# A change to a kernel

A Trainium2 kernel in raw Bass. Each change is traced through the code before it is run; then its result is given, and at the end why.

## The inputs

The reference program's inputs, by name, type and shape:

~~~text
x: float32 [96, 1024]
src: int32 [1632]
dst: int32 [1632]
edge_type_5: int32 [1632]
L0_gnn_edge_type_weights: float32 [4]
L0_gnn_wq: float32 [1024, 1024]
L0_gnn_bq: float32 [1024]
L0_gnn_wk: float32 [1024, 1024]
L0_gnn_bk: float32 [1024]
L0_gnn_wv: float32 [1024, 1024]
L0_gnn_bv: float32 [1024]
L0_gnn_wiq: float32 [1024, 1024]
L0_gnn_biq: float32 [1024]
L0_gnn_wik: float32 [1024, 1024]
L0_gnn_bik: float32 [1024]
L0_gnn_wiv: float32 [1024, 1024]
L0_gnn_biv: float32 [1024]
L0_gnn_wo: float32 [1024, 1024]
L0_gnn_bo: float32 [1024]
L1_gnn_W_self0: float32 [1024, 1024]
L1_gnn_W_neigh0: float32 [1024, 1024]
L1_gnn_b0: float32 [1024]
L1_gnn_W_self1: float32 [1024, 1024]
L1_gnn_W_neigh1: float32 [1024, 1024]
L1_gnn_b1: float32 [1024]
L2_gnn_W: float32 [1024, 1024]
L2_gnn_b: float32 [1024]
L3_gnn_W1: float32 [1024, 256]
L3_gnn_b1: float32 [256]
L3_gnn_W2: float32 [256, 1024]
L3_gnn_b2: float32 [1024]
~~~

## The kernel

This version passes the check below. Parts that the changes do not touch are left out, as marked.

~~~python
import concourse.bass as bass
from concourse import mybir
from contextlib import ExitStack
N, D, F = 96, 1024, 256
P = 128
KC = D // P
H, DH = 16, 64
NE, EC = 1632, 17
HB = D // 2
HC = KC // 2
TW = HC * N
SR, BR = 44, 76
LN_EPS = 1e-5
SCALE = 1.0 / DH ** 0.5
NO_EDGE = -1.0e30
TRI = 32768.0
UNITS, UNIT = 50, 2 * D
RAW, RING = 5, 10
Q, K, V, Q2, K2, V2, O, SAGE0, SAGE1, GCN2, GCN3A, GCN3B = range(12)
FIRST_UNIT = {Q: 0, K: 4, V: 8, Q2: 12, K2: 16, V2: 20, O: 24, SAGE0: 28, SAGE1: 36, GCN2: 44, GCN3A: 48, GCN3B: 49}
CHUNKS = 2 * UNITS
BY_DVE = 1
BEFORE = {i: 2 * u for i, u in FIRST_UNIT.items()}
EVENTS = [("h0T", 2), ("eqA", 2), ("eqB", 2), ("qT", 2), ("voids", 1), ("kT", 2), ("keyA", 2), ("keyB", 2),
          ("counts", 1), ("vT", 2), ("degrees", 1), ("q2T", 2), ("k2T", 2), ("scores0", 2), ("scores1", 2), ("probsT0", 2), ("probsT1", 2),
          ("headsT", 2), ("h1T", 2), ("mean1T", 2), ("rowsum", 1), ("hiddenT", 2), ("mean2T", 2), ("h2T", 2),
          ("h3T", 2), ("gT", 1)]
def bank_fills():
    count, out = [0] * 8, {}
    for t, (name, halves) in enumerate(EVENTS):
        for j in range(halves):
            b = 4 + 2 * (t % 2) + j
            count[b] += 1
            out[name, j] = (b, count[b])
    return out
FILL = bank_fills()
for _i in range(12):
    for _j in range(2):
        FILL[_i, _j] = (2 * (_i % 2) + _j, _i // 2 + 1)
WARM = {"h0T": 10, "eqA": 3, "h1T": 14, "hiddenT": 2, "h2T": 14, "h3T": 14}
PIECES = [(0, 5), (5, 9), (9, 13), (13, 17)]
ACT_HI = ["h0T", "qT", "kT", "vT", "headsT", "h1T", "mean1T", "hiddenT", "mean2T", "h2T", "h3T", "gT"]
HI_COUNT = {}
for _name in ACT_HI:
    for _j in range(1 if _name == "gT" else 2):
        HI_COUNT[_name, _j] = len(HI_COUNT) + 1
def gnn_kernel(nc, x_in, weights, biases, edges, edge_w, out):
    f32, f32r, bf16, i32 = mybir.dt.float32, mybir.dt.float32r, mybir.dt.bfloat16, mybir.dt.int32
    ALU, ACT, AX = mybir.AluOpType, mybir.ActivationFunctionType, mybir.AxisListType
    ctx = ExitStack()
    with ctx:
        def sb(name, shape, dt=f32):
            return ctx.enter_context(nc.sbuf_tensor(name, shape, dt))
        def sem(name):
            return ctx.enter_context(nc.semaphore(name))
        raw = sb("raw", [P, RAW, 2, D])
        w_hi = sb("w_hi", [P, RING, D], f32r)
        w_lo = sb("w_lo", [P, RING, D], f32r)
        x = sb("x", [N, D])
        h = sb("h", [N, D])
        ev = sb("ev", [N, 2, D])
        a_hi = sb("a_hi", [P, 3, KC, N], f32r)
        a_lo = sb("a_lo", [P, 3, KC, N], f32r)
        q2T = sb("q2T", [P, KC, N])
        k2T = sb("k2T", [P, KC, N])
        S = sb("S", [N, EC, N])
        PT = sb("PT", [N, EC, N])
# ... lines 68 to 78 left out
        ident = sb("ident", [N, N])
# ... lines 80 to 100 left out
        C = sb("C", [N, 2, N])
# ... lines 102 to 108 left out
        stats = sb("stats", [N, 2, 6])
# ... lines 110 to 116 left out
        psum = [ctx.enter_context(nc.psum_tensor(f"bank{b}", [P, HB], f32)) for b in range(8)]
# ... lines 118 to 121 left out
        hi_ready = sem("hi_ready")
        first_hi = sem("first_hi")
        ring_free = sem("ring_free")
        full = [sem(f"full{b}") for b in range(8)]
        drained = [sem(f"drained{b}") for b in range(8)]
        act_hi = sem("act_hi")
        centered = sem("centered")
        scaled = sem("scaled")
        eps_ready, var_ready, std_ready = sem("eps_ready"), sem("var_ready"), sem("std_ready")
        cleared, bias_hi, bias_lo = sem("cleared"), sem("bias_hi"), sem("bias_lo")
        warm_ready, sel_f_ready, sel_ready, ident_ready = sem("warm_ready"), sem("sel_f_ready"), sem("sel_ready"), sem("ident_ready")
        diag_ready, tri_ready, live_ready = sem("diag_ready"), sem("tri_ready"), sem("live_ready")
        onehots_ready, keys_ready = sem("onehots_ready"), sem("keys_ready")
        kind_ready, ew_ready, mask_ready = sem("kind_ready"), sem("ew_ready"), sem("mask_ready")
        mdeg_ready, sdeg_ready, dis_ready = sem("mdeg_ready"), sem("sdeg_ready"), sem("dis_ready")
        A1_ready, A23_ready = sem("A1_ready"), sem("A23_ready")
        max_ready, exp_ready, inverse_ready = sem("max_ready"), sem("exp_ready"), sem("inverse_ready")
        probs_ready = sem("probs_ready")
        pool_step, dve_step, act_step = sem("pool_step"), sem("dve_step"), sem("act_step")
        out_ready, stored = sem("out_ready"), sem("stored")
        def tcols(j):
            return slice(j * HC, (j + 1) * HC)
        def hcols(j):
            return slice(j * HB, (j + 1) * HB)
        def tview(b, rows=P, k=HC):
            return psum[b][0:rows, 0:k * N].rearrange("p (c n) -> p c n", n=N)
        block = ctx.enter_context(nc.Block())
        @block.sync
        def _(sp):
            for j in range(2):
                sp.dma_start(x[:, hcols(j)], x_in[:, hcols(j)]).then_inc(x_loaded[j], 16)
            def load(u, r):
                sp.dma_start(raw[:, r, :, :].rearrange("p c n -> p (c n)"), weights[u]).then_inc(raw_loaded[r], 16)
            load(0, 0)
            sp.dma_start(edges_i[:, :, :], edges).then_inc(edges_loaded, 16)
            sp.wait_ge(cleared, 1)
            for p in (0, 32, 64):
                sp.dma_start(b_raw[p:p + 12, :], biases).then_inc(biases_loaded, 16)
            sp.dma_start(ew[:, :], edge_w.to_broadcast([N, 4])).then_inc(ew_loaded, 16)
            for r in range(1, RAW):
                load(r, r)
            with sp.Fori(1, UNITS // RAW) as turn:
                for r in range(RAW):
                    sp.wait_ge(raw_used[r], turn * 2)
                    load(turn * RAW + r, r)
            for j in range(2):
                sp.wait_ge(out_ready, j + 1)
                sp.dma_start(out[:, hcols(j)], x[:, hcols(j)]).then_inc(stored, 16)
            sp.wait_ge(stored, 32)
        @block.gpsimd
        def _(pool):
            steps = [0]
            def step(ins):
                steps[0] += 1
                ins.then_inc(pool_step, 1)
                pool.wait_ge(pool_step, steps[0])
            g = nc.gpsimd
            step(g.memset(ident[:, :], 0.0))
            g.affine_select(out=ident[:, :], in_=ident[:, :], compare_op=ALU.not_equal, fill=1.0, base=0,
                            pattern=[[-1, N]], channel_multiplier=1).then_inc(ident_ready, 1)
            step(g.memset(sel_f, 0.0))
# ... lines 183 to 250 left out
            for k, (cc, AT) in enumerate(((1, A2T), (0, A3T))):
# ... lines 252 to 254 left out
                g.tensor_scalar(AT[:, :], atmp[:, 2 * k + 1, :], dis[:, 1, 2 * N + by:2 * N + by + 1], 0.0,
                                ALU.mult, ALU.add).then_inc(A23_ready, 1)
        @block.scalar
        def _(act):
            a = nc.scalar
            steps, done = [0], [BY_DVE]
            def step(ins):
                steps[0] += 1
                ins.then_inc(act_step, 1)
                act.wait_ge(act_step, steps[0])
            def weights_hi(upto):
                while done[0] < min(upto, CHUNKS):
                    s = done[0]
                    u, c = divmod(s, 2)
                    if c == 0 or s == BY_DVE:
                        act.wait_ge(raw_loaded[u % RAW], 16 * (u // RAW + 1))
                    if s >= RING:
                        act.wait_ge(ring_free, s - RING + 1)
                    a.activation(w_hi[:, s % RING, :], raw[:, u % RAW, c, :], ACT.Copy).then_inc(hi_ready, 1)
                    done[0] += 1
            def wait_full(key):
                b, n = FILL[key]
                act.wait_ge(full[b], n)
                return b
            def copy_out(i, halves=(0, 1), func=ACT.Copy, cols=HB):
                for j in halves:
                    b = wait_full((i, j))
                    a.activation(ev[:, i % 2, j * HB:j * HB + cols], psum[b][0:N, 0:cols], func)\
                        .then_inc(drained[b], 1)
            def acts_hi(name, slot, halves=(0, 1), k=HC):
                for j in halves:
                    b = wait_full((name, j))
                    a.activation(a_hi[:, slot, j * HC:j * HC + k, :], tview(b, k=k), ACT.Copy).then_inc(act_hi, 1)
            def transposed_out(name, j, tile, scale=1.0):
                b = wait_full((name, j))
                a.activation(tile[:, tcols(j), :], tview(b), ACT.Copy, scale=scale).then_inc(drained[b], 1)
            def norm(layer):
                act.wait_ge(var_ready, layer + 1)
                a.activation(std[:, 0:1], mv[:, 1:2], ACT.Sqrt, bias=eps[:, :]).then_inc(std_ready, 1)
            act.wait_ge(eps_ready, 1)
            a.activation(early[:, :], eps[:, :], ACT.Sqrt)
            norm(0)
            act.wait_ge(sel_f_ready, 1)
            a.activation(sel[:, :, :], sel_f, ACT.Copy).then_inc(sel_ready, 1)
            acts_hi("h0T", 0, (0,))
            weights_hi(2)
            acts_hi("h0T", 0, (1,))
            weights_hi(3)
            act.wait_ge(biases_loaded, 48)
            a.activation(b_parts[:, :], b_raw, ACT.Copy).then_inc(bias_hi, 1)
            weights_hi(BEFORE[K] + 2)
            copy_out(Q)
            weights_hi(BEFORE[V] + 1)
            acts_hi("qT", 1)
            weights_hi(BEFORE[V] + 4)
            copy_out(K)
            weights_hi(BEFORE[Q2] + 3)
# ... lines 312 to 314 left out
            weights_hi(BEFORE[Q2] + 7)
            act.wait_ge(ew_loaded, 16)
            step(a.activation(ews[:, 0, :], ew[:, :], ACT.Abs))
            step(a.activation(ews[:, 1, :], ews[:, 0, :], ACT.Exp, scale=-1.0))
            step(a.activation(ews[:, 2, :], ews[:, 1, :], ACT.Ln, bias=1.0))
            weights_hi(BEFORE[K2] + 4)
            acts_hi("vT", 0)
            weights_hi(BEFORE[K2] + 5)
            copy_out(Q2)
            weights_hi(BEFORE[V2] + 4)
            transposed_out("q2T", 0, q2T, SCALE)
            transposed_out("q2T", 1, q2T, SCALE)
            weights_hi(BEFORE[V2] + 7)
            copy_out(K2)
            transposed_out("k2T", 0, k2T)
            weights_hi(BEFORE[V2] + 7)
            for p in range(4):
                b, _ = FILL[f"scores{p // 2}", p % 2]
                act.wait_ge(max_ready, p + 1)
                for c in range(4):
                    hh = 4 * p + c
                    a.activation(S[:, hh, :], psum[b][0:N, c * N:(c + 1) * N], ACT.Exp, bias=nmax[:, hh:hh + 1],
                                 accum_out=rsum[:, 0, hh:hh + 1]).then_inc(exp_ready if c < 3 else drained[b], 1)
                weights_hi(BEFORE[V2] + 8 + 2 * p)
            copy_out(V2, (0,))
            for p in (0, 2):
                b = wait_full((f"probsT{p // 2}", p % 2))
                a.activation(PT[:, 4 * p:4 * p + 4, :], tview(b, N), ACT.Copy).then_inc(drained[b], 1)
            acts_hi("headsT", 1)
            weights_hi(BEFORE[SAGE0] + 3)
            norm(1)
            weights_hi(BEFORE[SAGE0] + 4)
            acts_hi("h1T", 2)
            acts_hi("mean1T", 0)
            b, n = FILL["degrees", 0]
            act.wait_ge(drained[b], n)
            a.activation(dis[:, 0, :], deg[:, :], ACT.Sqrt).then_inc(sdeg_ready, 1)
            weights_hi(BEFORE[SAGE1] + 3)
            copy_out(SAGE0, (0,), ACT.Relu)
            weights_hi(BEFORE[SAGE1] + 3)
            acts_hi("hiddenT", 1)
            acts_hi("mean2T", 2)
            weights_hi(BEFORE[GCN2] + 3)
            norm(2)
            weights_hi(BEFORE[GCN2] + 4)
            acts_hi("h2T", 0)
            weights_hi(BEFORE[GCN3A] + 3)
            norm(3)
            acts_hi("h3T", 1)
            weights_hi(CHUNKS)
            copy_out(GCN3A, (0,), ACT.Relu, F)
            acts_hi("gT", 2, (0,), 2)
        @block.vector
        def _(dve):
            v = nc.vector
            steps, done = [0], [0]
            def step(ins):
                steps[0] += 1
                ins.then_inc(dve_step, 1)
                dve.wait_ge(dve_step, steps[0])
            def weights_lo(upto):
                while done[0] < min(upto, CHUNKS):
                    s = done[0]
                    u, c = divmod(s, 2)
                    if s < BY_DVE:
                        dve.wait_ge(first_hi, s + 1)
                    else:
                        dve.wait_ge(hi_ready, s - BY_DVE + 1)
                    v.tensor_tensor(w_lo[:, s % RING, :], raw[:, u % RAW, c, :], w_hi[:, s % RING, :].bitcast(f32),
                                    ALU.subtract).then_inc(raw_used[u % RAW], 1)
                    done[0] += 1
            def wait_full(key):
                b, n = FILL[key]
                dve.wait_ge(full[b], n)
                return b
            def copy_out(i, j):
                b = wait_full((i, j))
                v.tensor_copy(ev[:, i % 2, hcols(j)], psum[b][0:N, :]).then_inc(drained[b], 1)
            def acts_lo(name, slot, halves=(0, 1), k=HC):
                for j in halves:
                    b, _ = FILL[name, j]
                    dve.wait_ge(act_hi, HI_COUNT[name, j])
                    v.tensor_tensor(a_lo[:, slot, j * HC:j * HC + k, :], tview(b, k=k),
                                    a_hi[:, slot, j * HC:j * HC + k, :].bitcast(f32), ALU.subtract)\
                        .then_inc(drained[b], 1)
            def transposed_out(name, j, tile):
                b = wait_full((name, j))
                v.tensor_copy(tile[:, tcols(j), :], tview(b)).then_inc(drained[b], 1)
            def residual(i):
                for j in range(2):
                    b = wait_full((i, j))
                    v.tensor_tensor(x[:, hcols(j)], psum[b][0:N, :], x[:, hcols(j)], ALU.add).then_inc(drained[b], 1)
                    dve.wait_ge(drained[b], FILL[i, j][1])
                    ins = v.bn_stats(stats[:, j, :], x[:, hcols(j)])
                    if j == 1:
                        step(ins)
                    else:
                        ins.then_inc(dve_step, 1)
                        steps[0] += 1
            def norm(layer, matrices):
                v.bn_aggr(mv[:, :], stats[:, :, :].rearrange("p a b -> p (a b)")).then_inc(var_ready, 1)
                dve.wait_ge(var_ready, layer + 1)
                v.tensor_scalar(h[:, hcols(0)], x[:, hcols(0)], mv[:, 0:1], 0.0, ALU.subtract, ALU.max)\
                    .then_inc(centered, 1)
                dve.wait_ge(std_ready, layer + 1)
                step(v.reciprocal(std[:, 1:2], std[:, 0:1]))
                for n, M in enumerate(matrices):
                    v.tensor_scalar(scaled_m[:, n, :], M[:, :], std[:, 1:2], None, ALU.mult).then_inc(scaled, 1)
                    if n == 0:
                        v.tensor_scalar(h[:, hcols(1)], x[:, hcols(1)], mv[:, 0:1], 0.0, ALU.subtract, ALU.max)\
                            .then_inc(centered, 1)
            v.memset(eps[:, :], LN_EPS).then_inc(eps_ready, 1)
            v.memset(warm[:, :], 0.0).then_inc(warm_ready, 1)
            v.memset(b_raw, 0.0).then_inc(cleared, 1)
            step(v.memset(rs[:, :].bitcast(f32), 0.0))
            for j in range(2):
                dve.wait_ge(x_loaded[j], 16)
                step(v.bn_stats(stats[:, j, :], x[:, hcols(j)]))
            dve.wait_ge(ident_ready, 1)
            norm(0, (ident,))
            dve.wait_ge(raw_loaded[0], 16)
            for s in range(BY_DVE):
                v.tensor_copy(w_hi[:, s, :], raw[:, 0, s, :]).then_inc(first_hi, 1)
            weights_lo(1)
            acts_lo("h0T", 0, (0,))
            weights_lo(2)
            acts_lo("h0T", 0, (1,))
            weights_lo(BEFORE[K] + 4)
            def mark_same(name, p):
                c0, c1 = PIECES[p]
                b = wait_full((name, p % 2))
                v.tensor_tensor(same[:, c0:c1, :], tview(b, N, c1 - c0),
                                pair[:, c0:c1].unsqueeze(2).to_broadcast([N, c1 - c0, N]), ALU.is_equal)\
                    .then_inc(drained[b], 1)
            dve.wait_ge(diag_ready, 1)
            mark_same("eqA", 0)
            mark_same("eqA", 1)
# ... lines 452 to 457 left out
            b = wait_full(("voids", 0))
            v.tensor_scalar(live[:, :], psum[b][0:N, 0:EC], 0.0, None, ALU.is_equal).then_inc(drained[b], 1)
            dve.wait_ge(drained[b], FILL["voids", 0][1])
            v.tensor_tensor(live[:, :], live[:, :], key[:, :], ALU.mult).then_inc(live_ready, 1)
            weights_lo(BEFORE[Q2] + 2)
            acts_lo("kT", 2)
            def last_keys(name, p):
                c0, c1 = PIECES[p]
                b = wait_full((name, p % 2))
                v.tensor_reduce(out=kmax[:, p, :], in_=tview(b, N, c1 - c0).rearrange("p c d -> p d c"), axis=AX.X,
                                op=ALU.max).then_inc(drained[b], 1)
            weights_lo(BEFORE[Q2] + 4)
            last_keys("keyA", 0)
# ... lines 471 to 474 left out
            for p in range(4):
                b, n = FILL[("keyA", "keyB")[p // 2], p % 2]
                dve.wait_ge(drained[b], n)
            step(v.tensor_tensor(kmax[:, 0:2, :], kmax[:, 0:2, :], kmax[:, 2:4, :], ALU.max))
            step(v.tensor_tensor(kmax[:, 0, :], kmax[:, 0, :], kmax[:, 1, :], ALU.max))
            step(v.tensor_copy(kind_i[:, 0, :], kmax[:, 0, :]))
            step(v.tensor_scalar(kind_i[:, 1, :], kind_i[:, 0, :], 7, None, ALU.bitwise_and))
            v.tensor_copy(kind[:, :], kind_i[:, 1, :]).then_inc(kind_ready, 1)
            dve.wait_ge(act_step, 3)
            v.scalar_tensor_tensor(ews[:, 3, :], ew[:, :], 0.0, ews[:, 2, :], ALU.max, ALU.add).then_inc(ew_ready, 1)
            weights_lo(BEFORE[Q2] + 7)
            b = wait_full(("counts", 0))
            v.tensor_copy(C[:, :, :], tview(b, N, 2)).then_inc(drained[b], 1)
            weights_lo(BEFORE[K2] + 2)
            acts_lo("vT", 0)
# ... lines 490 to 492 left out
            v.reciprocal(mdeg[:, 1, :], mdeg[:, 0, :]).then_inc(mdeg_ready, 1)
            v.tensor_scalar(deg[:, :], psum[b][0:N, 0:2 * N + 2], 1.0, None, ALU.add).then_inc(drained[b], 1)
            weights_lo(BEFORE[V2] + 5)
            transposed_out("k2T", 1, k2T)
            weights_lo(BEFORE[V2] + 6)
            def sums_inverted(p):
                heads = slice(4 * p, 4 * p + 4)
                dve.wait_ge(exp_ready, 3 * p + 3)
                b, n = FILL[f"scores{p // 2}", p % 2]
                dve.wait_ge(drained[b], n)
                v.reciprocal(rsum[:, 1, heads], rsum[:, 0, heads]).then_inc(inverse_ready, 1)
            for p in range(4):
                b = wait_full((f"scores{p // 2}", p % 2))
                v.tensor_reduce(out=nmax[:, 4 * p:4 * p + 4], in_=tview(b, N), axis=AX.X, op=ALU.max, negate=True)\
                    .then_inc(max_ready, 1)
                if p >= 1:
                    weights_lo(BEFORE[V2] + 6 + p)
                    sums_inverted(p - 1)
            weights_lo(BEFORE[V2] + 10)
            sums_inverted(3)
            weights_lo(BEFORE[O] + 3)
            copy_out(V2, 1)
            for p in (1, 3):
                b = wait_full((f"probsT{p // 2}", p % 2))
                v.tensor_copy(PT[:, 4 * p:4 * p + 4, :], tview(b, N)).then_inc(drained[b], 1)
            acts_lo("headsT", 1)
            weights_lo(BEFORE[SAGE0] + 2)
            residual(O)
            dve.wait_ge(A1_ready, 1)
            norm(1, (ident, A1T))
            weights_lo(BEFORE[SAGE0] + 4)
            acts_lo("h1T", 2)
            acts_lo("mean1T", 0)
            dve.wait_ge(sdeg_ready, 1)
            v.reciprocal(dis[:, 1, :], dis[:, 0, :]).then_inc(dis_ready, 1)
            weights_lo(BEFORE[SAGE0] + 8)
            b = wait_full(("rowsum", 0))
            for p in (0, 32):
                step(v.tensor_copy(rs[p:p + 12, :], psum[b][0:12, 0:N]))
            v.tensor_tensor(rs[64:76, :], psum[b][0:12, 0:N], rs[0:12, :].bitcast(f32), ALU.subtract)\
                .then_inc(drained[b], 1)
            weights_lo(BEFORE[SAGE1] + 2)
            b = wait_full((SAGE0, 1))
            v.tensor_scalar(ev[:, SAGE0 % 2, hcols(1)], psum[b][0:N, :], 0.0, None, ALU.max).then_inc(drained[b], 1)
            weights_lo(BEFORE[SAGE1] + 3)
            acts_lo("hiddenT", 1)
            acts_lo("mean2T", 2)
            weights_lo(BEFORE[GCN2] + 2)
            residual(SAGE1)
            dve.wait_ge(A23_ready, 2)
            norm(2, (A2T,))
            weights_lo(BEFORE[GCN2] + 4)
            acts_lo("h2T", 0)
            weights_lo(BEFORE[GCN3A] + 2)
            residual(GCN2)
            norm(3, (A3T,))
            weights_lo(BEFORE[GCN3A] + 3)
            acts_lo("h3T", 1)
            weights_lo(CHUNKS)
            acts_lo("gT", 2, (0,), 2)
            for j in range(2):
                b = wait_full((GCN3B, j))
                v.tensor_tensor(x[:, hcols(j)], psum[b][0:N, :], x[:, hcols(j)], ALU.add).then_inc(out_ready, 1)
        @block.tensor
        def _(pe):
            t = nc.tensor
            owed = [False]
            def refill(key):
                b, n = FILL[key]
                if n > 1:
                    pe.wait_ge(drained[b], n - 1)
                return b
            def wait_drained(key):
                b, n = FILL[key]
                pe.wait_ge(drained[b], n)
            def bias(i, opens=True):
                halves, cols = (1, F) if i == GCN3A else (2, HB)
                for j in range(halves):
                    b = refill((i, j))
                    if i == GCN2:
                        if j == 0:
                            wait_drained(("rowsum", 0))
                        lhs, rows = rs[:, :], BR
                    else:
                        lhs, rows = sel[:, i, :], SR
                    ins = t.matmul(psum[b][0:N, 0:cols], lhs, b_parts[0:rows, j * HB:j * HB + cols], start=opens,
                                   stop=False)
                    if owed[0]:
                        ins.then_inc(ring_free, 1)
                        owed[0] = False
            def keep_warm(name, count=None):
                b = refill((name, 0))
                for _ in range(count or WARM[name]):
                    t.matmul(psum[b][0:N, :], warm[:, 0:N], warm[:, :], start=True, stop=True)
            def wait_high(key):
                pe.wait_ge(act_hi, HI_COUNT[key])
            def product(i, slot, ready, first=0, last=True, begin=0, end=KC, opens=False):
                g0 = 2 * (FIRST_UNIT[i] + first)
                banks = [FILL[i, j][0] for j in range(2)]
                def term(k, n, j, start=False, stop=False):
                    lhs, rhs = ((a_hi, w_hi), (a_hi, w_lo), (a_lo, w_hi))[n]
                    return t.matmul(psum[banks[j]][0:N, :], lhs[:, slot, k, :], rhs[:, (g0 + k) % RING, hcols(j)],
                                    start=start, stop=stop)
                k = begin
                while k < end:
                    if k % HC == 0 and k > 0:
                        wait_drained((ready, k // HC))
                    if k == 0:
                        wait_high((ready, 0))
                        for kk in (0, 1):
                            wait_split(g0 + kk)
                            for n in (0, 1):
                                for j in range(2):
                                    term(kk, n, j, start=opens and kk == n == 0)
                        wait_drained((ready, 0))
                        for kk in (0, 1):
                            for j in range(2):
                                ins = term(kk, 2, j)
                            ins.then_inc(ring_free, 1)
                        k += 2
                    elif last and k == KC - 2:
                        for kk in (k, k + 1):
                            wait_split(g0 + kk)
                        for j in range(2):
                            for kk in (k, k + 1):
                                for n in range(3):
                                    ins = term(kk, n, j, stop=(kk == KC - 1 and n == 2))
                                if kk == k and j == 1:
                                    ins.then_inc(ring_free, 1)
                            ins.then_inc(full[banks[j]], 1)
                        owed[0] = True
                        k += 2
                    else:
                        wait_split(g0 + k)
                        for n in range(3):
                            for j in range(2):
                                ins = term(k, n, j)
                        ins.then_inc(ring_free, 1)
                        k += 1
            def wait_split(g):
                u, c = divmod(g, 2)
                pe.wait_ge(raw_used[u % RAW], 2 * (u // RAW) + c + 1)
            def transpose(name, tile, j):
                b = refill((name, j))
                for c in range(HC):
                    k = j * HC + c
                    ins = t.transpose(psum[b][:, c * N:(c + 1) * N], tile[:, k * P:(k + 1) * P], ident[:, :])
                ins.then_inc(full[b], 1)
            def aggregate(name, tile, AT, halves=2, k=HC, layer=None):
                for j in range(halves):
                    if layer is not None:
                        pe.wait_ge(centered, 2 * layer + j + 1)
                    b = refill((name, j))
                    for c in range(k):
                        kk = j * HC + c
                        ins = t.matmul(psum[b][:, c * N:(c + 1) * N], tile[:, kk * P:(kk + 1) * P], AT, start=True,
                                       stop=True)
                    ins.then_inc(full[b], 1)
            def transpose_result(name, i):
                for j in range(2):
                    wait_drained((i, j))
                    transpose(name, ev[:, i % 2, :], j)
            def compare_pairs(name, p):
                c0, c1 = PIECES[p]
                b = refill((name, p % 2))
                o = psum[b][0:N, 0:(c1 - c0) * N]
                t.matmul(o, ones[:, :], diag[:, c0:c1, :].rearrange("p c n -> p (c n)"), start=True, stop=False)
                t.matmul(o.rearrange("p (c n) -> p c n", n=N), ident_b[:, :],
                         tri_b[:, :].unsqueeze(1).to_broadcast([N, c1 - c0, N]), start=False, stop=True)\
                    .then_inc(full[b], 1)
            def pair_keys(name, p):
                c0, c1 = PIECES[p]
                b = refill((name, p % 2))
                for c in range(c0, c1):
                    ins = t.matmul(psum[b][0:N, (c - c0) * N:(c - c0 + 1) * N], oh_src[:, c, :], oh_key[:, c, :],
                                   start=True, stop=True)
                ins.then_inc(full[b], 1)
            pe.wait_ge(warm_ready, 1)
            keep_warm("h0T")
            pe.wait_ge(scaled, 1)
            aggregate("h0T", h, scaled_m[:, 0, :], layer=0)
            keep_warm("eqA")
            product(Q, 0, "h0T", end=2, last=False, opens=True)
            keep_warm("eqA", 1)
            product(Q, 0, "h0T", begin=2, end=6, last=False)
            pe.wait_ge(sel_ready, 1)
            pe.wait_ge(bias_lo, 1)
            bias(Q, opens=False)
            product(Q, 0, "h0T", begin=6)
            pe.wait_ge(ident_ready, 1)
            bias(K)
            product(K, 0, "h0T", end=2, last=False)
            pe.wait_ge(diag_ready, 1)
            pe.wait_ge(tri_ready, 1)
            for p in (0, 1):
                compare_pairs("eqA", p)
# ... lines 689 to 706 left out
            product(Q2, 1, "qT", end=2, last=False)
            pe.wait_ge(onehots_ready, 2 * EC)
            pe.wait_ge(keys_ready, 1)
            for p in (0, 1):
                pair_keys("keyA", p)
# ... lines 712 to 734 left out
            product(K2, 2, "kT", begin=6)
            bias(V2)
            product(V2, 0, "vT", end=2, last=False)
            transpose_result("k2T", K2)
            product(V2, 0, "vT", begin=2, end=3, last=False)
            pe.wait_ge(mask_ready, 1)
            for e in range(2):
                wait_drained(("q2T", e))
                wait_drained(("k2T", e))
                for j in range(2):
                    b = refill((f"scores{e}", j))
                    t.matmul(tview(b, N), ident[:, :], mask[:, :].unsqueeze(1).to_broadcast([N, HC, N]),
                             start=True, stop=False)
                    for c in range(HC):
                        rows, kk = slice(DH * j, DH * j + DH), HC * e + c
                        ins = t.matmul(psum[b][0:N, c * N:(c + 1) * N], q2T[rows, kk, :], k2T[rows, kk, :],
                                       start=False, stop=(c == HC - 1))
                    ins.then_inc(full[b], 1)
            product(V2, 0, "vT", begin=3)
            bias(O)
            for p in range(4):
                name = f"probsT{p // 2}"
                pe.wait_ge(probs_ready, p + 1)
                b = refill((name, p % 2))
                for c in range(4):
                    ins = t.transpose(psum[b][0:N, c * N:(c + 1) * N], S[:, 4 * p + c, :], ident[:, :])
                ins.then_inc(full[b], 1)
            for e in range(2):
                wait_drained((V2, e))
                for j in range(2):
                    wait_drained((f"probsT{e}", j))
                b = refill(("headsT", e))
                for c in range(HC):
                    for j in range(2):
                        head = 2 * (HC * e + c) + j
                        ins = t.matmul(psum[b][DH * j:DH * j + DH, c * N:(c + 1) * N],
                                       ev[:, V2 % 2, head * DH:(head + 1) * DH], PT[:, 8 * e + 4 * j + c, :],
                                       start=True, stop=True)
                ins.then_inc(full[b], 1)
            product(O, 1, "headsT")
            bias(SAGE0)
            keep_warm("h1T")
            pe.wait_ge(scaled, 2)
            aggregate("h1T", h, scaled_m[:, 0, :], layer=1)
            pe.wait_ge(scaled, 3)
            aggregate("mean1T", h, scaled_m[:, 1, :])
            product(SAGE0, 2, "h1T", last=False, end=4)
            pe.wait_ge(A23_ready, 1)
            b = refill(("rowsum", 0))
            t.matmul(psum[b][0:12, 0:N], bcol[:, :], A2T[:, :], start=True, stop=True).then_inc(full[b], 1)
            product(SAGE0, 2, "h1T", last=False, begin=4)
            product(SAGE0, 0, "mean1T", first=4)
            bias(SAGE1)
            keep_warm("hiddenT")
            transpose_result("hiddenT", SAGE0)
            aggregate("mean2T", ev[:, SAGE0 % 2, :], A1T[:, :])
            product(SAGE1, 1, "hiddenT", last=False)
            product(SAGE1, 2, "mean2T", first=4)
            bias(GCN2)
            keep_warm("h2T")
            pe.wait_ge(scaled, 4)
            aggregate("h2T", h, scaled_m[:, 0, :], layer=2)
            product(GCN2, 0, "h2T")
            bias(GCN3A)
            keep_warm("h3T")
            pe.wait_ge(scaled, 5)
            aggregate("h3T", h, scaled_m[:, 0, :], layer=3)
            b = FILL[GCN3A, 0][0]
            for k in range(KC):
                g = 2 * FIRST_UNIT[GCN3A] + k // 4
                if k % HC == 0:
                    wait_drained(("h3T", k // HC))
                    wait_split(g)
                r, c = g % RING, slice((k % 4) * F, (k % 4 + 1) * F)
                for n, (lhs, rhs) in enumerate(((a_hi, w_hi), (a_hi, w_lo), (a_lo, w_hi))):
                    ins = t.matmul(psum[b][0:N, 0:F], lhs[:, 1, k, :], rhs[:, r, c], start=False,
                                   stop=(k == KC - 1 and n == 2))
            ins.then_inc(full[b], 1)
            bias(GCN3B)
            wait_drained((GCN3A, 0))
            aggregate("gT", ev[:, GCN3A % 2, :], A3T[:, :], 1, 2)
            wait_drained(("gT", 0))
            for k in range(2):
                wait_split(2 * FIRST_UNIT[GCN3B] + k)
            for j in range(2):
                b = FILL[GCN3B, j][0]
                for k in range(2):
                    r = (2 * FIRST_UNIT[GCN3B] + k) % RING
                    for n, (lhs, rhs) in enumerate(((a_hi, w_hi), (a_hi, w_lo), (a_lo, w_hi))):
                        ins = t.matmul(psum[b][0:N, :], lhs[:, 2, k, :], rhs[:, r, hcols(j)], start=False,
                                       stop=(k == 1 and n == 2))
                ins.then_inc(full[b], 1)
WEIGHTS = [("L0_gnn_wq", True), ("L0_gnn_wk", True), ("L0_gnn_wv", True), ("L0_gnn_wiq", True), ("L0_gnn_wik", True),
           ("L0_gnn_wiv", True), ("L0_gnn_wo", True), ("L1_gnn_W_self0", False), ("L1_gnn_W_neigh0", False),
           ("L1_gnn_W_self1", False), ("L1_gnn_W_neigh1", False), ("L2_gnn_W", True), ("L3_gnn_W1", False),
           ("L3_gnn_W2", False)]
BIASES = ["L0_gnn_bq", "L0_gnn_bk", "L0_gnn_bv", "L0_gnn_biq", "L0_gnn_bik", "L0_gnn_biv", "L0_gnn_bo", "L1_gnn_b0",
          "L1_gnn_b1", "L2_gnn_b", "L3_gnn_b1", "L3_gnn_b2"]
def kernel(**inputs):
# ... lines 834 to 837 left out
    for name, transposed in WEIGHTS:
        w = np.asarray(inputs[name])
        w = w.T if transposed else w
        rows, cols = w.shape
        per = UNIT // cols
# ... lines 843 to 854 left out
    args = [nc.dram_tensor(f"in_{k}", a.shape, mybir.dt.from_np(a.dtype), kind="ExternalInput").ap()
            for k, a in arrays.items()]
    args.append(nc.dram_tensor("out_x", (N, D), mybir.dt.float32, kind="ExternalOutput").ap())
# ... lines 858 to 861 left out
~~~

## The check

Each version is built for the chip and then run in the instruction-level simulator with its race detector on. The run must end, and the outputs must be finite and agree with the reference within bounds. A version can fail by a data race, a semaphore race, a deadlock, NaN or inf, wrong values, a read of memory that it has not written, or a refusal by the build. The simulator fills memory that was never written with NaN and refuses most reads of bytes that still belong to an earlier tile.

## Change 1, to the kernel above

~~~diff
--- before.py
+++ after.py
@@ -37,7 +37,7 @@
 for _i in range(12):
     for _j in range(2):
         FILL[_i, _j] = (2 * (_i % 2) + _j, _i // 2 + 1)
-WARM = {"h0T": 10, "eqA": 3, "h1T": 14, "hiddenT": 2, "h2T": 14, "h3T": 14}
+WARM = {"h0T": 10, "eqA": 3, "hiddenT": 2}
 PIECES = [(0, 5), (5, 9), (9, 13), (13, 17)]
 ACT_HI = ["h0T", "qT", "kT", "vT", "headsT", "h1T", "mean1T", "hiddenT", "mean2T", "h2T", "h3T", "gT"]
 HI_COUNT = {}
@@ -138,7 +138,8 @@
         max_ready, exp_ready, inverse_ready = sem("max_ready"), sem("exp_ready"), sem("inverse_ready")
         probs_ready = sem("probs_ready")
         pool_step, dve_step, act_step = sem("pool_step"), sem("dve_step"), sem("act_step")
-        out_ready, stored = sem("out_ready"), sem("stored")
+        left_ready, right_ready, stored = sem("left_ready"), sem("right_ready"), sem("stored")
+        x_kept = sem("x_kept")
         def tcols(j):
             return slice(j * HC, (j + 1) * HC)
         def hcols(j):
@@ -165,7 +166,7 @@
                     sp.wait_ge(raw_used[r], turn * 2)
                     load(turn * RAW + r, r)
             for j in range(2):
-                sp.wait_ge(out_ready, j + 1)
+                sp.wait_ge((left_ready, right_ready)[j], 1)
                 sp.dma_start(out[:, hcols(j)], x[:, hcols(j)]).then_inc(stored, 16)
             sp.wait_ge(stored, 32)
         @block.gpsimd
@@ -288,7 +289,11 @@
             def transposed_out(name, j, tile, scale=1.0):
                 b = wait_full((name, j))
                 a.activation(tile[:, tcols(j), :], tview(b), ACT.Copy, scale=scale).then_inc(drained[b], 1)
-            def norm(layer):
+            def norm(layer, i=None):
+                for j in range(2 if layer > 0 else 0):
+                    b, n = FILL[i, j]
+                    act.wait_ge(drained[b], n)
+                    a.activation(x[:, hcols(j)], psum[b][0:N, :], ACT.Copy).then_inc(x_kept, 1)
                 act.wait_ge(var_ready, layer + 1)
                 a.activation(std[:, 0:1], mv[:, 1:2], ACT.Sqrt, bias=eps[:, :]).then_inc(std_ready, 1)
             act.wait_ge(eps_ready, 1)
@@ -335,14 +340,15 @@
                     hh = 4 * p + c
                     a.activation(S[:, hh, :], psum[b][0:N, c * N:(c + 1) * N], ACT.Exp, bias=nmax[:, hh:hh + 1],
                                  accum_out=rsum[:, 0, hh:hh + 1]).then_inc(exp_ready if c < 3 else drained[b], 1)
-                weights_hi(BEFORE[V2] + 8 + 2 * p)
-            copy_out(V2, (0,))
+                weights_hi(BEFORE[V2] + (8, 10, 12, 12)[p])
             for p in (0, 2):
+                if p == 2:
+                    copy_out(V2, (0,))
                 b = wait_full((f"probsT{p // 2}", p % 2))
                 a.activation(PT[:, 4 * p:4 * p + 4, :], tview(b, N), ACT.Copy).then_inc(drained[b], 1)
             acts_hi("headsT", 1)
             weights_hi(BEFORE[SAGE0] + 3)
-            norm(1)
+            norm(1, O)
             weights_hi(BEFORE[SAGE0] + 4)
             acts_hi("h1T", 2)
             acts_hi("mean1T", 0)
@@ -355,15 +361,17 @@
             acts_hi("hiddenT", 1)
             acts_hi("mean2T", 2)
             weights_hi(BEFORE[GCN2] + 3)
-            norm(2)
+            norm(2, SAGE1)
             weights_hi(BEFORE[GCN2] + 4)
             acts_hi("h2T", 0)
             weights_hi(BEFORE[GCN3A] + 3)
-            norm(3)
+            norm(3, GCN2)
             acts_hi("h3T", 1)
             weights_hi(CHUNKS)
             copy_out(GCN3A, (0,), ACT.Relu, F)
             acts_hi("gT", 2, (0,), 2)
+            b = wait_full((GCN3B, 1))
+            a.activation(x[:, hcols(1)], psum[b][0:N, :], ACT.Copy).then_inc(right_ready, 1)
         @block.vector
         def _(dve):
             v = nc.vector
@@ -400,20 +408,18 @@
             def transposed_out(name, j, tile):
                 b = wait_full((name, j))
                 v.tensor_copy(tile[:, tcols(j), :], tview(b)).then_inc(drained[b], 1)
-            def residual(i):
+            def statistics(i):
                 for j in range(2):
                     b = wait_full((i, j))
-                    v.tensor_tensor(x[:, hcols(j)], psum[b][0:N, :], x[:, hcols(j)], ALU.add).then_inc(drained[b], 1)
-                    dve.wait_ge(drained[b], FILL[i, j][1])
-                    ins = v.bn_stats(stats[:, j, :], x[:, hcols(j)])
-                    if j == 1:
-                        step(ins)
-                    else:
-                        ins.then_inc(dve_step, 1)
-                        steps[0] += 1
+                    v.bn_stats(stats[:, j, :], psum[b][0:N, :]).then_inc(drained[b], 1)
+                for j in range(2):
+                    b, n = FILL[i, j]
+                    dve.wait_ge(drained[b], n)
             def norm(layer, matrices):
                 v.bn_aggr(mv[:, :], stats[:, :, :].rearrange("p a b -> p (a b)")).then_inc(var_ready, 1)
                 dve.wait_ge(var_ready, layer + 1)
+                if layer > 0:
+                    dve.wait_ge(x_kept, 2 * layer - 1)
                 v.tensor_scalar(h[:, hcols(0)], x[:, hcols(0)], mv[:, 0:1], 0.0, ALU.subtract, ALU.max)\
                     .then_inc(centered, 1)
                 dve.wait_ge(std_ready, layer + 1)
@@ -421,6 +427,8 @@
                 for n, M in enumerate(matrices):
                     v.tensor_scalar(scaled_m[:, n, :], M[:, :], std[:, 1:2], None, ALU.mult).then_inc(scaled, 1)
                     if n == 0:
+                        if layer > 0:
+                            dve.wait_ge(x_kept, 2 * layer)
                         v.tensor_scalar(h[:, hcols(1)], x[:, hcols(1)], mv[:, 0:1], 0.0, ALU.subtract, ALU.max)\
                             .then_inc(centered, 1)
             v.memset(eps[:, :], LN_EPS).then_inc(eps_ready, 1)
@@ -510,14 +518,14 @@
                     sums_inverted(p - 1)
             weights_lo(BEFORE[V2] + 10)
             sums_inverted(3)
-            weights_lo(BEFORE[O] + 3)
-            copy_out(V2, 1)
             for p in (1, 3):
+                if p == 3:
+                    copy_out(V2, 1)
                 b = wait_full((f"probsT{p // 2}", p % 2))
                 v.tensor_copy(PT[:, 4 * p:4 * p + 4, :], tview(b, N)).then_inc(drained[b], 1)
             acts_lo("headsT", 1)
             weights_lo(BEFORE[SAGE0] + 2)
-            residual(O)
+            statistics(O)
             dve.wait_ge(A1_ready, 1)
             norm(1, (ident, A1T))
             weights_lo(BEFORE[SAGE0] + 4)
@@ -538,21 +546,20 @@
             acts_lo("hiddenT", 1)
             acts_lo("mean2T", 2)
             weights_lo(BEFORE[GCN2] + 2)
-            residual(SAGE1)
+            statistics(SAGE1)
             dve.wait_ge(A23_ready, 2)
             norm(2, (A2T,))
             weights_lo(BEFORE[GCN2] + 4)
             acts_lo("h2T", 0)
             weights_lo(BEFORE[GCN3A] + 2)
-            residual(GCN2)
+            statistics(GCN2)
             norm(3, (A3T,))
             weights_lo(BEFORE[GCN3A] + 3)
             acts_lo("h3T", 1)
             weights_lo(CHUNKS)
             acts_lo("gT", 2, (0,), 2)
-            for j in range(2):
-                b = wait_full((GCN3B, j))
-                v.tensor_tensor(x[:, hcols(j)], psum[b][0:N, :], x[:, hcols(j)], ALU.add).then_inc(out_ready, 1)
+            b = wait_full((GCN3B, 0))
+            v.tensor_copy(x[:, hcols(0)], psum[b][0:N, :]).then_inc(left_ready, 1)
         @block.tensor
         def _(pe):
             t = nc.tensor
@@ -580,6 +587,12 @@
                     if owed[0]:
                         ins.then_inc(ring_free, 1)
                         owed[0] = False
+            def residual(i, layer, opens):
+                for j in range(2):
+                    b = refill((i, j))
+                    if layer > 0:
+                        pe.wait_ge(x_kept, 2 * layer - 1 + j)
+                    t.matmul(psum[b][0:N, :], ident[:, :], x[:, hcols(j)], start=opens, stop=False)
             def keep_warm(name, count=None):
                 b = refill((name, 0))
                 for _ in range(count or WARM[name]):
@@ -750,9 +763,12 @@
                         ins = t.matmul(psum[b][0:N, c * N:(c + 1) * N], q2T[rows, kk, :], k2T[rows, kk, :],
                                        start=False, stop=(c == HC - 1))
                     ins.then_inc(full[b], 1)
-            product(V2, 0, "vT", begin=3)
-            bias(O)
+            product(V2, 0, "vT", begin=3, end=6, last=False)
             for p in range(4):
+                if p == 2:
+                    product(V2, 0, "vT", begin=6)
+                    bias(O)
+                    residual(O, 0, opens=False)
                 name = f"probsT{p // 2}"
                 pe.wait_ge(probs_ready, p + 1)
                 b = refill((name, p % 2))
@@ -773,7 +789,7 @@
                 ins.then_inc(full[b], 1)
             product(O, 1, "headsT")
             bias(SAGE0)
-            keep_warm("h1T")
+            residual(SAGE1, 1, opens=True)
             pe.wait_ge(scaled, 2)
             aggregate("h1T", h, scaled_m[:, 0, :], layer=1)
             pe.wait_ge(scaled, 3)
@@ -784,43 +800,47 @@
             t.matmul(psum[b][0:12, 0:N], bcol[:, :], A2T[:, :], start=True, stop=True).then_inc(full[b], 1)
             product(SAGE0, 2, "h1T", last=False, begin=4)
             product(SAGE0, 0, "mean1T", first=4)
-            bias(SAGE1)
+            bias(SAGE1, opens=False)
             keep_warm("hiddenT")
             transpose_result("hiddenT", SAGE0)
             aggregate("mean2T", ev[:, SAGE0 % 2, :], A1T[:, :])
             product(SAGE1, 1, "hiddenT", last=False)
             product(SAGE1, 2, "mean2T", first=4)
             bias(GCN2)
-            keep_warm("h2T")
+            residual(GCN2, 2, opens=False)
             pe.wait_ge(scaled, 4)
             aggregate("h2T", h, scaled_m[:, 0, :], layer=2)
             product(GCN2, 0, "h2T")
             bias(GCN3A)
-            keep_warm("h3T")
+            residual(GCN3B, 3, opens=True)
             pe.wait_ge(scaled, 5)
             aggregate("h3T", h, scaled_m[:, 0, :], layer=3)
             b = FILL[GCN3A, 0][0]
-            for k in range(KC):
-                g = 2 * FIRST_UNIT[GCN3A] + k // 4
-                if k % HC == 0:
-                    wait_drained(("h3T", k // HC))
-                    wait_split(g)
-                r, c = g % RING, slice((k % 4) * F, (k % 4 + 1) * F)
+            for e in range(2):
+                g = 2 * FIRST_UNIT[GCN3A] + e
+                wait_split(g)
+                wait_high(("h3T", e))
                 for n, (lhs, rhs) in enumerate(((a_hi, w_hi), (a_hi, w_lo), (a_lo, w_hi))):
-                    ins = t.matmul(psum[b][0:N, 0:F], lhs[:, 1, k, :], rhs[:, r, c], start=False,
-                                   stop=(k == KC - 1 and n == 2))
+                    if n == 2:
+                        wait_drained(("h3T", e))
+                    for q in range(HC):
+                        ins = t.matmul(psum[b][0:N, 0:F], lhs[:, 1, HC * e + q, :],
+                                       rhs[:, g % RING, q * F:(q + 1) * F], start=False,
+                                       stop=(e == 1 and n == 2 and q == HC - 1))
             ins.then_inc(full[b], 1)
-            bias(GCN3B)
+            bias(GCN3B, opens=False)
             wait_drained((GCN3A, 0))
             aggregate("gT", ev[:, GCN3A % 2, :], A3T[:, :], 1, 2)
-            wait_drained(("gT", 0))
             for k in range(2):
                 wait_split(2 * FIRST_UNIT[GCN3B] + k)
+            wait_high(("gT", 0))
             for j in range(2):
                 b = FILL[GCN3B, j][0]
-                for k in range(2):
-                    r = (2 * FIRST_UNIT[GCN3B] + k) % RING
-                    for n, (lhs, rhs) in enumerate(((a_hi, w_hi), (a_hi, w_lo), (a_lo, w_hi))):
+                for n, (lhs, rhs) in enumerate(((a_hi, w_hi), (a_hi, w_lo), (a_lo, w_hi))):
+                    if n == 2:
+                        wait_drained(("gT", 0))
+                    for k in range(2):
+                        r = (2 * FIRST_UNIT[GCN3B] + k) % RING
                         ins = t.matmul(psum[b][0:N, :], lhs[:, 2, k, :], rhs[:, r, hcols(j)], start=False,
                                        stop=(k == 1 and n == 2))
                 ins.then_inc(full[b], 1)
~~~

### Trace

1. Hunks in order.
 - `WARM`: drops h1T, h2T and h3T.
 - Semaphores: `out_ready` becomes `left_ready` and `right_ready`; `x_kept` is new.
 - SP: waits on the two new semaphores before the output DMAs.
 - ScalarE `norm(layer, i)`: copies the PSUM of product i into x, incrementing `x_kept`.
 - ScalarE scores loop: `weights_hi` targets become 48, 50, 52, 52, and `copy_out(V2)` moves to p == 2.
 - ScalarE end: copies GCN3B half 1 into x.
 - VectorE: `residual` becomes `statistics` (bn_stats from PSUM); `norm` waits on `x_kept`; `weights_lo(BEFORE[O] + 3)` goes; `copy_out(V2, 1)` moves; the last add becomes a half-0 copy.
 - TensorE: new `residual` (ident times x); V2 is split around the probsT loop; the residuals open or join groups; GCN3A and GCN3B loops are reordered.

2. Banks. Products use `2 * (i % 2) + j`: O (i=6) has banks 0,1 fill 4; SAGE0 banks 2,3 fill 4; SAGE1 banks 0,1 fill 5; GCN2 banks 2,3 fill 5; GCN3A bank 0 fill 6; GCN3B banks 2,3 fill 6. Events use only banks 4 to 7.

3. `statistics` increments `drained[b]` while ScalarE has still to read that bank. Can TensorE refill it too early? For O, `drained[0]` reaches 4 at bn_stats. The next writer is `residual(SAGE1, 1, opens=True)`, which adds `pe.wait_ge(x_kept, 2 * layer - 1 + j)`, that is 1 and 2. These are the increments of the O copies. The early refill is closed there.

4. SAGE1's copies give `x_kept` 3 and 4. The next writer of bank 0 is `bias(GCN3A)`, which waits only for `drained[0] >= 5`. However, `residual(GCN2, 2)` stands earlier on TensorE and waits for 3 and 4, so the copies are finished. GCN2's copies give 5 and 6; the next writer of banks 2,3 is `residual(GCN3B, 3)`, waiting for 5 and 6. Closed.

5. Do VectorE and ScalarE collide in a bank? ScalarE does `act.wait_ge(drained[b], n)` before its read, and bn_stats of that bank carries the increment on completion. While ScalarE reads bank 0, VectorE may be in bank 1. The Trainium skill's PSUM page keeps engines apart by bank and quadrant, so these are separate.

6. x as a TensorE operand. `residual(O, 0)` has no wait on `x_loaded`. VectorE waited for both halves before bn_stats, then `centered` 1 and 2 reached TensorE through `aggregate("h0T", ..., layer=0)`. So the DMA is ordered before the read. `ident` was awaited by `ident_ready`. Both operands are f32, 96 contraction rows by 512 columns, one bank: legal, as `mask` times `ident` already has that form at 384 columns.

7. Overwrites of x. ScalarE writes x half 0 in norm(1) after `drained[0] >= 4`; that follows `full[0]`, which follows TensorE's product O and the residual matmuls reading x, as matmuls complete in order. The layer-0 VectorE reads of x precede through `centered`. For SAGE1, `residual(SAGE1)` read x before the later `full`, and VectorE's norm(1) reads precede h1T. The same chain holds for GCN2.

8. VectorE reads of the new x. `norm` waits `x_kept >= 2 * layer - 1` before half 0 (1, 3, 5) and `2 * layer` before half 1 (2, 4, 6). One engine, in order, makes these increments, so no other increment can meet them. `stats` is read by bn_aggr after both `drained` waits, which replace the removed `step`.

9. Does the norm deadlock? ScalarE: two copies needing drained, then `var_ready`. VectorE: bn_stats twice, bn_aggr, then `x_kept`, then `std_ready`. TensorE's residual needs only `x_kept`. No cycle.

10. Accumulation groups. O: `bias(O)` starts, residual and product add. SAGE1: residual starts in banks 0,1; `bias(SAGE1, opens=False)` and both products add; in between TensorE writes banks 2,3 (SAGE0) and 4 to 7 only. GCN2: bias starts. GCN3B: residual starts; between, bank 0 and event banks; then `bias(GCN3B, opens=False)`. No `first_mm` clears an open bank. Arithmetic: x1 + sage, x2 + gcn2, x3 + gcn3, each with the kept x, matches the former adds.

11. Ring counts around V2. BEFORE[V2]=40. Before scores, TensorE freed chunks to 42, so `ring_free` is 43. ScalarE's largest target, 52, needs 51 - 9 = 42: no block. `product(V2, begin=3, end=6)` needs splits 43 to 45; VectorE did `weights_lo(46)` before scores. `begin=6` needs 46 and 47; `weights_lo(48)` comes at p = 2 and `weights_hi(48)` after p = 0. Closed.

12. probsT order. TensorE: p = 0, 1, then V2's end, `bias(O)`, residual, then p = 2, 3. ScalarE: probsT0 half 0, V2 half 0, probsT1 half 0. VectorE mirrors with half 1. TensorE's V2 tail waits on neither; `bias(O)` waits `drained[0] >= 3`, K2's copy, already made. The `probs_ready` producer is in lines left out; its inputs from `inverse_ready` are unaltered.

13. Is the removed `weights_lo(51)` needed sooner? `product(O)` first needs 48 and 49; `weights_lo(50)` stands before the PT copies. VectorE then does acts_lo headsT and `weights_lo(58)`. ScalarE's `weights_hi(59)` needs `ring_free` 49: chunk 47 is released by `bias(O)`, chunk 48 by product O after headsT half 0 drains. Raw unit 29 needs chunk 49 subtracted, already done. No cycle.

14. `owed`: product O pays at `bias(SAGE0)`, SAGE0 at `bias(SAGE1)`, GCN2 at `bias(GCN3A)`; residual comes after or apart from these, so no release is lost.

15. GCN3A loop: g = 96, 97; `wait_split(g)` covers w_hi and w_lo; `wait_high(("h3T", e))` covers a_hi; n == 2 waits drained for a_lo. The weight slice `q * F` equals the former `(k % 4) * F`. The last matmul carries stop and `full`. GCN3B: `wait_high` and `wait_drained(("gT", 0))` cover a_hi and a_lo; chunk 98 comes from `weights_lo(BEFORE[GCN3A] + 3)` and chunk 99 from `weights_lo(CHUNKS)`, both issued before acts_lo gT. Stop falls at n == 2, k == 1, the last trip.

16. End: VectorE copies bank 2, ScalarE bank 3, each after its `full`. Old x readers (norm(3) and residual GCN3B) precede `full`. SP waits on each half's own semaphore.

17. Forecast: no fault found. The riskiest access is ScalarE's PSUM read after `drained` has already been raised; `pe.wait_ge(x_kept, 2 * layer - 1 + j)` closes it, by TensorE order for bank 0's fill 6. A pass is expected.

Verdict before the run: it passes the check (chance of passing: 90 in 100).

### Result

The version passed the check.

## Why change 1 passed

A near version failed with a data race:

~~~text
PsumBankConflict: PSUM bank conflict (core 0): Activation READ(bank0) and the earlier DVE READ(bank0) both use PSUM bank 0, partitions 0-31, and nothing orders them: the earlier instruction is DVE instruction #113 and engine Activation is only synchronized with DVE instructions through #110.
Prior Instruction I-879 : DVE BNStats wait:S[full0]>=4 out=[dt.float32@stats_set:[[12, 96], [1, 6]]] in=[dt.float32@bank0_set:[[512, 96], [1, 512]]]  update:S[drained0]++1
Current Instruction I-492 : ACT Activation wait:S[full0]>=4 out=[dt.float32@x_set:[[1024, 96], [1, 512]]] in=[dt.float32@bank0_set:[[512, 96], [1, 512]], 0, 1, 0] func=ActivationFunctionType.Copy  update:S[x_kept]++1
~~~

From that version to this one (the hunks that bear on the fault; 7 others are left out):

~~~diff
--- before.py
+++ after.py
@@ -293,5 +292,6 @@
             def norm(layer, i=None):
                 for j in range(2 if layer > 0 else 0):
-                    b = wait_full((i, j))
+                    b, n = FILL[i, j]
+                    act.wait_ge(drained[b], n)
                     a.activation(x[:, hcols(j)], psum[b][0:N, :], ACT.Copy).then_inc(x_kept, 1)
                 act.wait_ge(var_ready, layer + 1)
@@ -370,7 +371,6 @@
             copy_out(GCN3A, (0,), ACT.Relu, F)
             acts_hi("gT", 2, (0,), 2)
-            for j in range(2):
-                b = wait_full((GCN3B, j))
-                a.activation(x[:, j * HB:j * HB + HB // 2], psum[b][0:N, 0:HB // 2], ACT.Copy).then_inc(left_ready, 1)
+            b = wait_full((GCN3B, 1))
+            a.activation(x[:, hcols(1)], psum[b][0:N, :], ACT.Copy).then_inc(right_ready, 1)
         @block.vector
         def _(dve):
@@ -557,7 +559,6 @@
             weights_lo(CHUNKS)
             acts_lo("gT", 2, (0,), 2)
-            for j in range(2):
-                b = wait_full((GCN3B, j))
-                v.tensor_copy(x[:, j * HB + HB // 2:(j + 1) * HB], psum[b][0:N, HB // 2:]).then_inc(right_ready, 1)
+            b = wait_full((GCN3B, 0))
+            v.tensor_copy(x[:, hcols(0)], psum[b][0:N, :]).then_inc(left_ready, 1)
         @block.tensor
         def _(pe):
~~~

The fragile place is ScalarE's new copy in `norm(layer, i)`: it reads the same whole bank that `statistics` reads on VectorE with `v.bn_stats(stats[:, j, :], psum[b][0:N, :])`. The passing code makes ScalarE wait for the increment carried by that bn_stats: `act.wait_ge(drained[b], n)`.

The near version had `b = wait_full((i, j))` there. Its message shows both instructions waiting on `full0` >= 4: I-879, the BNStats, incrementing `drained0`, and I-492, the Activation, incrementing `x_kept`. Both were released by the same matmul, so nothing ordered the two reads of bank 0. With the `drained` wait, the read follows the BNStats.

The rule that reads of one bank and quadrant by two engines need an order stands in the message. The Trainium skill's PSUM page agrees: ScalarE-read with VectorE-read of one bank and quadrant raised the collision on trn2.

The near version also split each GCN3B bank by columns between the two engines, both behind `full`; likely a second conflict, not run to. Here VectorE takes bank 2 and ScalarE bank 3.

Since `drained` now rises before ScalarE's read, the bank must not be refilled on it alone. `pe.wait_ge(x_kept, 2 * layer - 1 + j)` holds back the SAGE1 and GCN3B openings, and `residual(GCN2, 2, opens=False)` stands before `bias(GCN3A)` on TensorE.

The trace in hindsight. Step 5 decided it: it cites `act.wait_ge(drained[b], n)`, the line absent from the near version's `norm`, and the bank rule. Step 16 separates the last copies, banks 2 and 3. Step 17 instead ranks the early refill as riskiest, a real risk that steps 3 and 4 close, though the shown failure was step 5's.

Step 9 is false where it says "TensorE's residual needs only `x_kept`": `residual` first calls `refill((i, j))`, which waits on `drained[b]`, for example 4 for SAGE1, and for layer 0 it does not wait on `x_kept` at all. No cycle follows, as an earlier bn_stats (SAGE1, GCN3B) or an earlier copy out of the bank (O, GCN2) supplies that count.

Step 12 leaves the `probs_ready` producer to left-out lines; the pass settles that in the simulator.

To carry over. When a PSUM result gains a second reader on another engine, check that one read waits on the other's completion rather than both on the matmul's semaphore, and that the bank's next writer also waits for the later reader.
